# Target attention pooling: a PReLU scorer, masked softmax and weighted key sum

A Trainium2 kernel in raw Bass, and a series of changes to it. Each change is traced through the code, then its result is given.

The kernel walks 128 tiles of 16 batch rows of 200 keys each, a tile's keys laid out as 128 partitions by 25 columns, in unrolled steps of four phases. TensorE transposes a tile's keys in seven batches through PSUM banks `trP`; ScalarE and VectorE move them into one of two halves of `keysT`, and TensorE multiplies that half by per-row weights which GpSimd builds. ScalarE adds the bias, VectorE applies the PReLU, and TensorE scores into `scoreP`; after every fourth tile the logits are masked and normalised, and the probabilities return in key layout through a DRAM scratch. Five steps behind, VectorE multiplies the first `JV` key columns of a tile while TensorE pools the remainder into `partP`, and both partial sums meet in `pooledP`. Ordering between engines is by counting semaphores, whose awaited values in the loop are computed from the tile, group or round number, except for the constant waits on `zeroed` and `consts_done`.

## The reference

~~~python
import numpy as np
import jax
import jax.numpy as jnp
def _softmax(x, axis=-1):
    return jax.nn.softmax(x, axis=axis)
def _gelu(x):
    return jax.nn.gelu(x, approximate=True)
def _silu(x):
    return jax.nn.silu(x)
def _sigmoid(x):
    return jax.nn.sigmoid(x)
def _layernorm(x, axis=-1, eps=1e-05):
    m = jnp.mean(x, axis=axis, keepdims=True)
    v = jnp.var(x, axis=axis, keepdims=True)
    return (x - m) / jnp.sqrt(v + eps)
def _scatter_add(tgt, idx, src, axis=0):
    return tgt.at[idx].add(src)
def _segment_sum(src, seg, n):
    return jax.ops.segment_sum(src, seg, n)
kernel_name = 'mk_rec_standalone_d1_rec_r8_ef249e'
def setup_inputs(seed: int=0):
    np.random.seed(seed)
    _w = jnp.asarray
    def _rec_inputs():
        import jax
        import jax.numpy as jnp
        _rk = jax.random.key(seed)
        r_q = -9.80646e-05 + 1.00041 * jax.random.normal(jax.random.fold_in(_rk, 1), (2048, 128), jnp.float32)
        r_k = -9.97791e-05 + 0.999858 * jax.random.normal(jax.random.fold_in(_rk, 2), (2048, 200, 128), jnp.float32)
        r_mask = jax.random.randint(jax.random.fold_in(_rk, 3), (2048, 200), 0, 2, jnp.int32)
        return (r_q, r_k, r_mask)
    r_q, r_k, r_mask = _rec_inputs()
    def _L0_rec_setup():
        import jax, jax.numpy as jnp
        import numpy as np
        B, L, D, H = (512, 200, 128, 64)
        NEG = -1000000000.0
        key = jax.random.key(seed)
        ks = jax.random.split(key, 6)
        q = jax.random.normal(ks[0], (B, D), dtype=jnp.float32)
        k = jax.random.normal(ks[1], (B, L, D), dtype=jnp.float32)
        mask = jax.random.randint(ks[2], (B, L), 0, 2, dtype=jnp.int32)
        W1 = jax.random.normal(ks[3], (4 * D, H), dtype=jnp.float32) * (1.0 / np.sqrt(4 * D))
        b1 = jnp.zeros((H,), dtype=jnp.float32)
        alpha = jnp.full((1,), 0.25, dtype=jnp.float32)
        W2 = jax.random.normal(ks[4], (H, 1), dtype=jnp.float32) * (1.0 / np.sqrt(H))
        b2 = jnp.zeros((1,), dtype=jnp.float32)
        return {'q': q, 'k': k, 'mask': mask, 'W1': W1, 'b1': b1, 'alpha': alpha, 'W2': W2, 'b2': b2}
    _L0_rec_all = _L0_rec_setup()
    _L0_rec_in = {k: v for k, v in _L0_rec_all.items() if k in ('W1', 'b1', 'alpha', 'W2', 'b2')}
    del _L0_rec_all
    return {'r_q': r_q, 'r_k': r_k, 'r_mask': r_mask, 'L0_rec_W1': _L0_rec_in['W1'], 'L0_rec_b1': _L0_rec_in['b1'], 'L0_rec_alpha': _L0_rec_in['alpha'], 'L0_rec_W2': _L0_rec_in['W2'], 'L0_rec_b2': _L0_rec_in['b2']}
def reference(r_q, r_k, r_mask, L0_rec_W1, L0_rec_b1, L0_rec_alpha, L0_rec_W2, L0_rec_b2):
    import jax
    import jax.numpy as jnp
    def _L0_rec_ref(q, k, mask, W1, b1, alpha, W2, b2):
        import jax, jax.numpy as jnp
        import numpy as np
        B, L, D, H = (512, 200, 128, 64)
        NEG = -1000000000.0
        qe = jnp.broadcast_to(q[:, None, :], k.shape)
        feat = jnp.concatenate([qe, k, qe - k, qe * k], axis=-1)
        h = feat @ W1 + b1
        h = jnp.where(h >= 0, h, alpha[0] * h)
        a = (h @ W2 + b2)[..., 0]
        a = jnp.where(mask == 0, jnp.float32(NEG), a)
        w = jax.nn.softmax(a, axis=-1)
        return jnp.einsum('bl,bld->bd', w, k)
    y = _L0_rec_ref(r_q, r_k, r_mask, L0_rec_W1, L0_rec_b1, L0_rec_alpha, L0_rec_W2, L0_rec_b2)
    return y
_drawn_inputs = setup_inputs
def setup_inputs(seed=0):
    import zlib
    import numpy as np
    out = dict(_drawn_inputs(seed))
    spreads = {'L0_rec_b1': (0.0, 0.275)}
    factors = {}
    for name, (base, spread) in spreads.items():
        noise = np.random.default_rng([zlib.crc32(name.encode()), seed]).standard_normal(out[name].shape)
        drawn = base * np.exp(spread * noise) if base else spread * noise
        out[name] = jnp.asarray(drawn.astype(out[name].dtype))
    for name, factor in factors.items():
        out[name] = (out[name] * factor).astype(out[name].dtype)
    return out
~~~

## The kernel

This version passes the check below.

~~~python
from contextlib import ExitStack
import concourse.bass as bass
from concourse import mybir
F32 = mybir.dt.float32
I32 = mybir.dt.int32
ALU = mybir.AluOpType
ACT = mybir.ActivationFunctionType
AX_X = mybir.AxisListType.X
P = 128
B, L, D, H = 2048, 200, 128, 64
SUB = 16
KP = P // SUB
J = L // KP
TILES = B // SUB
GT = 4
GB = GT * SUB
GROUPS = TILES // GT
SLOTS = 8
LAG = 5
PAIRS = SUB // 2
PHASES = 4
BATCH = 4
BATCHES = [(j, min(j + BATCH, J)) for j in range(0, J, BATCH)]
NB = len(BATCHES)
QUADS = 4
QP = P // QUADS
HALF_Q = QP // 2
NEG = -1000000000.0
JV = 13
POOL_CUTS = [JV] + [JV + (J - JV) * q // (PHASES - 1) for q in range(PHASES)]
EVEN, ODD = (NB + 1) // 2, NB // 2
def ge(eng, sem, value):
    if not isinstance(value, int) or value > 0:
        eng.wait_ge(sem, value)
def run_steps(eng, step):
    for s in range(SLOTS):
        step(0, s)
    with eng.Fori(1, TILES // SLOTS - 1) as it:
        for s in range(SLOTS):
            step(it, s)
    for n in range(TILES - SLOTS, TILES + LAG + 1):
        step(n // SLOTS, n % SLOTS)
def tile_at(it, s, back=0):
    at = s - back
    return it * SLOTS + at, at % SLOTS, it * (SLOTS // GT) + at // GT, at % GT
def round_of(it, s, back=0):
    return it + (s - back) // SLOTS
def inside(n, least, end):
    return not isinstance(n, int) or least <= n < end
def attention_pooling(nc, r_q, r_k, r_mask, W1, b1, alpha, W2, b2, out):
    k_tiles = r_k.rearrange("(n b) (i j) d -> n (b i) (j d)", b=SUB, i=KP)
    mask_rows = r_mask.rearrange("(g s c w) l -> g c s w l", s=GT, c=QUADS, w=SUB // QUADS)
    out_rows = out.rearrange("(g s p) d -> g p s d", s=GT, p=SUB)
    probs_dram = nc.dram_tensor("probs_scratch", [2, P, L], F32, kind="Internal").ap()
    probs_tiles = probs_dram.rearrange("x (c h s w) (i j) -> x h s c (w i) j", c=QUADS, h=2, s=GT, i=KP)[:, 0]
    with ExitStack() as ctx:
        def sb(name, shape, dt=F32):
            return ctx.enter_context(nc.sbuf_tensor(name, shape, dt))
        def ps(name, shape):
            return ctx.enter_context(nc.psum_tensor(name, shape, F32))
        def sem(name):
            return ctx.enter_context(nc.semaphore(name))
        keys = sb("keys", [P, SLOTS, J * D])
        keysT = sb("keysT", [P, 2, J * P])
        weff = sb("weff", [P, 2, SUB, H])
        weff_q = sb("weff_q", [P, SUB, H])
        hidden = sb("hidden", [P, 2, PAIRS // 2, L])
        act = sb("act", [P, 2, PAIRS // 2, L])
        masks = sb("masks", [P, 2, L], I32)
        masked = sb("masked", [P, 2, L], I32)
        logits = sb("logits", [P, L])
        expd = sb("expd", [P, L])
        probs = sb("probs", [P, 2, L])
        probs_k = sb("probs_k", [P, 2, GT, J])
        pool_w = sb("pool_w", [P, 2, J - JV, SUB])
        parts = sb("parts", [P, 2, D])
        products = sb("products", [P, JV * D])
        parts_v = sb("parts_v", [P, 2, D])
        pooled = sb("pooled", [SUB, 2, GT * D])
        neg_max = sb("neg_max", [P, 1])
        exp_sum = sb("exp_sum", [P, 1])
        inv_sum = sb("inv_sum", [P, 1])
        ident = sb("ident", [P, P])
        own_b = sb("own_b", [P, SUB])
        quad_b = sb("quad_b", [P, SUB])
        neg = sb("neg", [P, L])
        q_sb = sb("q_sb", [P, B // P, D])
        qT = sb("qT", [P, B])
        w1 = sb("w1", [P, 4, H])
        wq_f = sb("wq_f", [P, H])
        wk_f = sb("wk_f", [P, H])
        wp_f = sb("wp_f", [P, H])
        wsum = sb("wsum", [P, 2, H])
        al = sb("al", [P, 1])
        sgn2 = sb("sgn2", [P, 1])
        sgn = sb("sgn", [P, 1])
        b1c = sb("b1c", [P, 1])
        b1s = sb("b1s", [P, 1])
        b2c = sb("b2c", [P, 1])
        w2c = sb("w2c", [P, 1])
        w2win = sb("w2win", [P, 2 * HALF_Q - 2])
        bias = sb("bias", [P, B // 2])
        trP = [ps(f"trP{x}", [P, BATCH * P]) for x in range(2)]
        hP = [ps(f"hP{x}", [P, 512]) for x in range(2)]
        scoreP = ps("scoreP", [P, 512])
        partP = ps("partP", [P, 512])
        pooledP = ps("pooledP", [P, 512])
        keys_in = [sem(f"keys_in{x}") for x in range(SLOTS)]
        mask_in = [sem(f"mask_in{x}") for x in range(2)]
        params_in = sem("params_in")
        consts_done = sem("consts_done")
        consts_base = sem("consts_base")
        zeroed = sem("zeroed")
        fold = sem("fold")
        qT_trans = sem("qT_trans")
        qT_done = sem("qT_done")
        bias_mm = sem("bias_mm")
        setup_done = sem("setup_done")
        trans_done = sem("trans_done")
        keysT_even = sem("keysT_even")
        keysT_odd = sem("keysT_odd")
        products_done = sem("products_done")
        parts_v_done = sem("parts_v_done")
        weffq_done = sem("weffq_done")
        weff_done = sem("weff_done")
        main_done = sem("main_done")
        hidden_done = sem("hidden_done")
        act_done = sem("act_done")
        score_done = sem("score_done")
        logits_read = sem("logits_read")
        mask_ready = sem("mask_ready")
        logits_masked = sem("logits_masked")
        max_done = sem("max_done")
        exp_done = sem("exp_done")
        inv_done = sem("inv_done")
        probs_done = sem("probs_done")
        probs_out = sem("probs_out")
        probs_in = [sem(f"probs_in{x}") for x in range(2 * GT)]
        poolw_done = sem("poolw_done")
        part_done = sem("part_done")
        parts_done = sem("parts_done")
        pooled_done = sem("pooled_done")
        pooled_moved = sem("pooled_moved")
        out_done = [sem(f"out_done{x}") for x in range(2)]
        PARAMS = 9 * 16
        CONSTS = 4 + QUADS + 2
        block = ctx.enter_context(nc.Block())
        @block.sync
        def _(sp):
            def load_keys(n, s):
                sp.dma_start(keys[:, s, :], k_tiles[n]).then_inc(keys_in[s], 16)
            def load_mask(g, x):
                for c in range(QUADS):
                    sp.dma_start(masks[QP * c:QP * c + HALF_Q, x, :],
                                 mask_rows[g, c]).then_inc(mask_in[x], 16)
            sp.dma_start(w1[:], W1.rearrange("(c p) h -> p c h", p=P)).then_inc(params_in, 16)
            sp.dma_start(al[:], alpha.rearrange("(a b) -> a b", b=1).broadcast_to([P, 1])).then_inc(params_in, 16)
            sp.dma_start(b2c[:], b2.rearrange("(a b) -> a b", b=1).broadcast_to([P, 1])).then_inc(params_in, 16)
            for r in range(2):
                sp.dma_start(b1c[H * r:H * r + H, :], b1.rearrange("(a b) -> a b", b=1)).then_inc(params_in, 16)
                sp.dma_start(w2c[H * r:H * r + H, :], W2).then_inc(params_in, 16)
            q_v = r_q.rearrange("(t p) d -> p t d", p=P)
            load_keys(0, 0)
            for h in range(2):
                sp.dma_start(q_sb[:, 8 * h:8 * h + 8, :], q_v[:, 8 * h:8 * h + 8, :]).then_inc(params_in, 16)
            for n in range(1, SLOTS):
                load_keys(n, n)
                if n == 2:
                    sp.wait_ge(zeroed, 1)
                    load_mask(0, 0)
                    load_mask(1, 1)
            def step(it, s):
                n = tile_at(it, s)[0]
                if s % GT == 2 and inside(n, GT, TILES - GT):
                    g, x = tile_at(it, s)[2] + 1, (s // GT + 1) % 2
                    ge(sp, mask_ready, g - 1)
                    sp.wait_ge(zeroed, 1)
                    load_mask(g, x)
                if inside(n, LAG, TILES - SLOTS + LAG):
                    ge(sp, products_done, n - LAG + 1)
                    ge(sp, part_done, n - LAG + 1)
                    load_keys(n - LAG + SLOTS, (s - LAG) % SLOTS)
                if (s - LAG - 1) % GT == GT - 1 and inside(n, LAG + GT, TILES + LAG + 1):
                    g, x = tile_at(it, s, LAG + 1)[2], (s - LAG - 1) % SLOTS // GT
                    ge(sp, pooled_moved, g + 1)
                    sp.dma_start(out_rows[g], pooled[:, x, :].rearrange("p (s d) -> p s d", s=GT)
                                 ).then_inc(out_done[x], 16)
            run_steps(sp, step)
            for x in range(2):
                sp.wait_ge(out_done[x], 16 * (GROUPS // 2))
        @block.gpsimd
        def _(pool):
            g_ = nc.gpsimd
            g_.memset(ident[:], 0.0).then_inc(consts_base, 1)
            g_.memset(own_b[:], 1.0).then_inc(consts_base, 1)
            g_.memset(quad_b[:], 0.0).then_inc(consts_base, 1)
            g_.memset(neg[:], NEG).then_inc(consts_done, 1)
            pool.wait_ge(consts_base, 3)
            g_.affine_select(out=ident[:], in_=ident[:], compare_op=ALU.not_equal, fill=1.0, base=0,
                             pattern=[[-1, P]], channel_multiplier=1).then_inc(consts_done, 1)
            g_.affine_select(out=own_b[:], in_=own_b[:], compare_op=ALU.is_ge, fill=0.0, base=0,
                             pattern=[[-KP, SUB]], channel_multiplier=1).then_inc(consts_base, 1)
            pool.wait_ge(consts_base, 4)
            g_.affine_select(out=own_b[:], in_=own_b[:], compare_op=ALU.is_ge, fill=0.0, base=KP - 1,
                             pattern=[[KP, SUB]], channel_multiplier=-1).then_inc(consts_done, 1)
            for c in range(QUADS):
                if c:
                    pool.wait_ge(consts_base, 4 + c)
                g_.affine_select(out=quad_b[:], in_=quad_b[:], compare_op=ALU.not_equal, fill=1.0,
                                 base=-QP * c, pattern=[[-1, SUB]], channel_multiplier=1
                                 ).then_inc(consts_base if c < QUADS - 1 else consts_done, 1)
            pool.wait_ge(setup_done, 1)
            def weights(n, x):
                if isinstance(n, int):
                    q_n = qT[:, n * SUB:(n + 1) * SUB]
                else:
                    q_n = qT[:, bass.ds(n * SUB, SUB)]
                ge(pool, weff_done, n)
                g_.tensor_tensor(weff_q[:], q_n.unsqueeze(2).broadcast_to([P, SUB, H]),
                                 wp_f[:].unsqueeze(1).broadcast_to([P, SUB, H]), ALU.mult
                                 ).then_inc(weffq_done, 1)
                ge(pool, weffq_done, n + 1)
                ge(pool, main_done, (n - 1) * PHASES)
                g_.tensor_tensor(weff[:, x, :, :], weff_q[:], wk_f[:].unsqueeze(1).broadcast_to([P, SUB, H]),
                                 ALU.add).then_inc(weff_done, 1)
            weights(0, 0)
            def step(it, s):
                n = tile_at(it, s)[0]
                if inside(n, LAG, TILES + LAG):
                    m, ms, _, sg = tile_at(it, s, LAG)
                    x = ms // GT % 2
                    pool.wait_ge(probs_in[GT * x + sg], (round_of(it, s, LAG) + 1) * 16)
                    ge(pool, part_done, m - 1)
                    g_.tensor_tensor(pool_w[:, ms % 2, :, :],
                                     probs_k[:, x, sg, JV:J].unsqueeze(2).broadcast_to([P, J - JV, SUB]),
                                     own_b[:].unsqueeze(1).broadcast_to([P, J - JV, SUB]), ALU.mult
                                     ).then_inc(poolw_done, 1)
                if inside(n, 0, TILES - 1):
                    weights(n + 1, (s + 1) % 2)
            run_steps(pool, step)
        @block.scalar
        def _(act_e):
            a_ = nc.scalar
            act_e.wait_ge(setup_done, 1)
            def hidden_pairs(n, s, q):
                ge(act_e, main_done, n * PHASES + q + 1)
                for k in range(2):
                    u = 2 * q + k
                    a, v = u // (PAIRS // 2), u % (PAIRS // 2)
                    if v == 0:
                        ge(act_e, act_done, 2 * n + a - 1)
                    if isinstance(n, int):
                        bias_u = bias[:, n * PAIRS + u:n * PAIRS + u + 1]
                    else:
                        bias_u = bias[:, bass.ds(n * PAIRS + u, 1)]
                    a_.activation(hidden[:, a, v, :], hP[q % 2][:, k * L:(k + 1) * L], ACT.Identity,
                                  bias=bias_u).then_inc(hidden_done, 1)
            def move_batch(n, s, b):
                if b == 0:
                    ge(act_e, main_done, (n - 1) * PHASES)
                ge(act_e, trans_done, n * NB + b + 1)
                j0, j1 = BATCHES[b]
                a_.activation(keysT[:, s % 2, j0 * P:j1 * P], trP[(s * NB + b) % 2][:, 0:(j1 - j0) * P],
                              ACT.Copy).then_inc(keysT_even, 1)
            for b in range(0, NB, 2):
                move_batch(0, 0, b)
            def step(it, s):
                n = tile_at(it, s)[0]
                if inside(n, LAG + 1, TILES + LAG + 1):
                    m, ms, _, _ = tile_at(it, s, LAG + 1)
                    ge(act_e, part_done, m + 1)
                    ge(act_e, pooled_done, m - 1)
                    a_.activation(parts[:, ms % 2, :], partP[:, 0:D], ACT.Copy).then_inc(parts_done, 1)
                for q in range(PHASES):
                    if inside(n, 0, TILES - 1):
                        move_batch(n + 1, (s + 1) % SLOTS, 2 * q)
                    scored = s % GT == 0 and inside(n, GT, TILES + 1)
                    g, x = tile_at(it, s, GT)[2], (s // GT + 1) % 2
                    if q == 2 and scored:
                        ge(act_e, poolw_done, (g - 1) * GT)
                        ge(act_e, products_done, (g - 1) * GT)
                        ge(act_e, probs_done, g + 1)
                        act_e.dma_start(probs_dram[x], probs[:, x, :]).then_inc(probs_out, 16)
                    t = q + 1 if s % GT == 1 else 0
                    if (q == 3 and scored) or (t in range(1, GT) and inside(n, GT, TILES + GT)):
                        g, x = tile_at(it, s, GT)[2], (s // GT + 1) % 2
                        if t == 0:
                            ge(act_e, probs_out, (g + 1) * 16)
                        act_e.dma_start(probs_k[:, x, t, :], probs_tiles[x, t]
                                        ).then_inc(probs_in[GT * x + t], 16)
                    if q == 1 and scored:
                        ge(act_e, max_done, g + 1)
                        ge(act_e, probs_done, g)
                        a_.activation(expd[:], logits[:], ACT.Exp, bias=neg_max[:], accum_out=exp_sum[:]
                                      ).then_inc(exp_done, 1)
                    if inside(n, 0, TILES):
                        hidden_pairs(n, s, q)
                    if q == 2 and (s - LAG - 1) % GT == GT - 1 and inside(n, LAG + GT, TILES + LAG + 1):
                        _, ms, g, _ = tile_at(it, s, LAG + 1)
                        x = ms // GT % 2
                        ge(act_e, pooled_done, (g + 1) * GT)
                        ge(act_e, out_done[x], round_of(it, s, LAG + 1) * 16)
                        a_.activation(pooled[:, x, :], pooledP[0:SUB, :], ACT.Copy).then_inc(pooled_moved, 1)
            run_steps(act_e, step)
        @block.vector
        def _(dve):
            v_ = nc.vector
            v_.memset(scoreP[:], 0.0)
            v_.memset(partP[:], 0.0)
            v_.memset(w2win[:], 0.0).then_inc(fold, 1)
            v_.memset(masks[:].rearrange("p a l -> p (a l)"), 0).then_inc(zeroed, 1)
            dve.wait_ge(params_in, PARAMS)
            v_.tensor_scalar(sgn2[:], al[:], 1.0, 2.0, ALU.is_le, ALU.mult).then_inc(fold, 1)
            v_.tensor_tensor(wsum[:, 0, :], w1[:, 0, :], w1[:, 2, :], ALU.add).then_inc(fold, 1)
            v_.tensor_tensor(wsum[:, 1, :], w1[:, 1, :], w1[:, 2, :], ALU.subtract).then_inc(fold, 1)
            dve.wait_ge(fold, 4)
            v_.tensor_scalar(sgn[:], sgn2[:], 1.0, None, ALU.subtract).then_inc(fold, 1)
            dve.wait_ge(fold, 5)
            v_.tensor_scalar(wq_f[:], wsum[:, 0, :], sgn[:], None, ALU.mult)
            v_.tensor_scalar(wk_f[:], wsum[:, 1, :], sgn[:], None, ALU.mult)
            v_.tensor_scalar(wp_f[:], w1[:, 3, :], sgn[:], None, ALU.mult)
            v_.tensor_scalar(b1s[:], b1c[:], sgn[:], None, ALU.mult)
            for r in range(2):
                v_.tensor_scalar(w2win[H * r:H * r + H, HALF_Q - 2 + r:HALF_Q - 1 + r],
                                 w2c[H * r:H * r + H, :], sgn[H * r:H * r + H, :], None, ALU.mult
                                 ).then_inc(fold, 1)
            for t in range(B // P // BATCH):
                dve.wait_ge(qT_trans, t + 1)
                v_.tensor_copy(qT[:, t * BATCH * P:(t + 1) * BATCH * P], trP[t % 2][:]).then_inc(qT_done, 1)
            for c in range(2):
                dve.wait_ge(bias_mm, c + 1)
                v_.tensor_scalar(bias[:, c * 512:(c + 1) * 512], hP[c][:], b1s[:], None, ALU.add
                                 ).then_inc(fold, 1)
            dve.wait_ge(fold, 9)
            dve.wait_ge(consts_done, 4)
            v_.tensor_copy(sgn2[:], sgn[:]).then_inc(setup_done, 1)
            def move_batch(n, s, b):
                if b == 1:
                    ge(dve, main_done, (n - 1) * PHASES)
                ge(dve, trans_done, n * NB + b + 1)
                j0, j1 = BATCHES[b]
                v_.tensor_copy(keysT[:, s % 2, j0 * P:j1 * P], trP[(s * NB + b) % 2][:, 0:(j1 - j0) * P]
                               ).then_inc(keysT_odd, 1)
            def activate(n, s, a):
                ge(dve, hidden_done, (2 * n + a + 1) * (PAIRS // 2))
                ge(dve, score_done, 2 * n + a - 1)
                h_ = hidden[:, a, :, :].rearrange("p v l -> p (v l)")
                v_.scalar_tensor_tensor(act[:, a, :, :].rearrange("p v l -> p (v l)"), h_, al[:], h_,
                                        ALU.mult, ALU.max).then_inc(act_done, 1)
            def mask_scores(g, x):
                ge(dve, score_done, (g + 1) * (2 * GT))
                ge(dve, exp_done, g)
                v_.tensor_scalar(logits[:].rearrange("p (i j) -> p j i", i=KP),
                                 scoreP[:, 0:L].rearrange("p (j i) -> p j i", i=KP), b2c[:], None, ALU.add
                                 ).then_inc(logits_read, 1)
                dve.wait_ge(consts_done, 1)
                ge(dve, logits_read, g + 1)
                ge(dve, mask_ready, g + 1)
                v_.copy_predicated(logits[:], masked[:, x, :], neg[:]).then_inc(logits_masked, 1)
                ge(dve, logits_masked, g + 1)
                v_.tensor_reduce(neg_max[:], logits[:], AX_X, ALU.max, negate=True).then_inc(max_done, 1)
            def normalise(g, x):
                ge(dve, exp_done, g + 1)
                v_.reciprocal(inv_sum[:], exp_sum[:]).then_inc(inv_done, 1)
                ge(dve, inv_done, g + 1)
                ge(dve, probs_out, (g - 1) * 16)
                v_.tensor_scalar(probs[:, x, :], expd[:], inv_sum[:], None, ALU.mult).then_inc(probs_done, 1)
            for b in range(1, NB, 2):
                move_batch(0, 0, b)
            def multiply(it, s):
                m, ms, _, sg = tile_at(it, s, LAG)
                x = ms // GT
                dve.wait_ge(probs_in[GT * x + sg], (round_of(it, s, LAG) + 1) * 16)
                dve.wait_ge(keys_in[ms], (round_of(it, s, LAG) + 1) * 16)
                ge(dve, parts_v_done, m)
                v_.tensor_tensor(products[:].rearrange("p (j d) -> p j d", d=D),
                                 keys[:, ms, 0:JV * D].rearrange("p (j d) -> p j d", d=D),
                                 probs_k[:, x, sg, 0:JV].unsqueeze(2).broadcast_to([P, JV, D]), ALU.mult
                                 ).then_inc(products_done, 1)
            def add_products(m, ms):
                ge(dve, products_done, m + 1)
                ge(dve, pooled_done, m - 1)
                v_.tensor_reduce(parts_v[:, ms % 2, :], products[:].rearrange("p (j d) -> p d j", d=D),
                                 AX_X, ALU.add).then_inc(parts_v_done, 1)
            def step(it, s):
                n = tile_at(it, s)[0]
                scored = s % GT == 0 and inside(n, GT, TILES + 1)
                g, x = tile_at(it, s, GT)[2], (s // GT + 1) % 2
                for q in range(PHASES):
                    if 2 * q + 1 < NB and inside(n, 0, TILES - 1):
                        move_batch(n + 1, (s + 1) % SLOTS, 2 * q + 1)
                    if q == 0 and scored:
                        mask_scores(g, x)
                    if inside(n, LAG, TILES + LAG):
                        if q == (2 if scored else 0):
                            multiply(it, s)
                        if q == 2 and not scored:
                            add_products(*tile_at(it, s, LAG)[:2])
                    if q == 1 and scored:
                        normalise(g, x)
                    if q % 2 and inside(n, 0, TILES):
                        activate(n, s, q // 2)
                    if q == 2 and s % GT == 1 and inside(n, 0, TILES):
                        dve.wait_ge(mask_in[s // GT], (it + 1) * (16 * QUADS))
                        ge(dve, logits_masked, tile_at(it, s)[2] - 1)
                        v_.tensor_scalar(masked[:, s // GT, :], masks[:, s // GT, :], 0, None, ALU.is_equal
                                         ).then_inc(mask_ready, 1)
                    if q == 3 and scored and inside(n, LAG, TILES + LAG):
                        add_products(*tile_at(it, s, LAG)[:2])
            run_steps(dve, step)
        @block.tensor
        def _(pe):
            t_ = nc.tensor
            pe.wait_ge(params_in, PARAMS)
            pe.wait_ge(consts_done, 4)
            for t in range(B // P):
                if t % BATCH == 0 and t >= 2 * BATCH:
                    pe.wait_ge(qT_done, t // BATCH - 1)
                mm = t_.transpose(trP[t // BATCH % 2][:, t % BATCH * P:(t % BATCH + 1) * P], q_sb[:, t, :],
                                  ident[:])
                if t % BATCH == BATCH - 1:
                    mm.then_inc(qT_trans, 1)
            pe.wait_ge(fold, 7)
            pe.wait_ge(qT_done, B // P // BATCH)
            for c in range(2):
                for r in range(2):
                    mm = t_.matmul(hP[c][H * r:H * r + H, :], wq_f[:],
                                   qT[:, 1024 * c:1024 * (c + 1)].rearrange("p (n c a r) -> p r n a c", c=QUADS, a=2, r=2)[:, r],
                                   start=True, stop=True)
                mm.then_inc(bias_mm, 1)
            def transpose_batch(n, s, rnd, b):
                if b == 0:
                    pe.wait_ge(keys_in[s], (rnd + 1) * 16)
                if b == 0:
                    ge(pe, keysT_odd, n * ODD)
                elif b == 1 or b % 2 == 0:
                    ge(pe, keysT_even, n * EVEN + b // 2)
                else:
                    ge(pe, keysT_odd, n * ODD + b // 2)
                j0, j1 = BATCHES[b]
                for j in range(j0, j1):
                    mm = t_.transpose(trP[(s * NB + b) % 2][:, (j - j0) * P:(j - j0 + 1) * P],
                                      keys[:, s, j * D:(j + 1) * D], ident[:])
                mm.then_inc(trans_done, 1)
            def first_layer(n, s, q):
                if q == 0:
                    ge(pe, keysT_even, (n + 1) * EVEN)
                    ge(pe, keysT_odd, (n + 1) * ODD)
                    ge(pe, weff_done, n + 1)
                ge(pe, hidden_done, 2 * (n * PHASES + q - 1))
                kT = keysT[:, s % 2, :].rearrange("p (j c) -> p j c", j=J)
                for k in range(2):
                    for r in range(2):
                        b = 4 * (2 * (q % 2) + k) + 2 * (q // 2) + r
                        mm = t_.matmul(hP[q % 2][H * r:H * r + H, k * L:(k + 1) * L], weff[:, s % 2, b, :],
                                       kT[:, :, b * KP:(b + 1) * KP], start=True, stop=True)
                mm.then_inc(main_done, 1)
            def second_layer(n, s, g, a):
                ge(pe, act_done, 2 * n + a + 1)
                if s % GT == 0 and a == 0:
                    ge(pe, logits_read, g)
                t = 2 * (s % GT) + a
                for c in range(QUADS):
                    mm = t_.matmul(scoreP[QP * c:QP * c + HALF_Q, 0:L],
                                   w2win[:, HALF_Q - 2 - 2 * t:2 * HALF_Q - 2 - 2 * t],
                                   act[:, a, c, :], start=(t == 0), stop=(t == 2 * GT - 1))
                mm.then_inc(score_done, 1)
            def pool_keys(m, ms, q):
                if q == 1:
                    ge(pe, poolw_done, m + 1)
                    ge(pe, parts_done, m)
                for j in range(POOL_CUTS[q], POOL_CUTS[q + 1]):
                    c = (j - JV) % QUADS
                    mm = t_.matmul(partP[QP * c:QP * c + SUB, 0:D], pool_w[:, ms % 2, j - JV, :],
                                   keys[:, ms, j * D:(j + 1) * D], start=(j - JV < QUADS),
                                   stop=(j + QUADS >= J))
                if q == PHASES - 1:
                    mm.then_inc(part_done, 1)
            def add_parts(m, ms, g):
                ge(pe, parts_done, m + 1)
                if ms % GT == 0:
                    ge(pe, pooled_moved, g)
                sums = pooledP[0:SUB, (ms % GT) * D:(ms % GT + 1) * D]
                t_.matmul(sums, quad_b[:], parts[:, ms % 2, :], start=True, stop=False)
                ge(pe, parts_v_done, m + 1)
                t_.matmul(sums, own_b[:], parts_v[:, ms % 2, :], start=False, stop=True
                          ).then_inc(pooled_done, 1)
            pe.wait_ge(setup_done, 1)
            for b in range(NB):
                transpose_batch(0, 0, 0, b)
            def step(it, s):
                n = tile_at(it, s)[0]
                for q in range(PHASES):
                    if inside(n, 0, TILES - 1):
                        for b in range(2 * q, min(2 * q + 2, NB)):
                            transpose_batch(n + 1, (s + 1) % SLOTS, round_of(it, s, -1), b)
                    if q == 1 and inside(n, 1, TILES + 1):
                        second_layer(n - 1, (s - 1) % SLOTS, tile_at(it, s, 1)[2], 1)
                    if q == 3 and inside(n, 0, TILES):
                        second_layer(n, s, tile_at(it, s)[2], 0)
                    if inside(n, 0, TILES):
                        first_layer(n, s, q)
                    if q == 1 and inside(n, LAG + 1, TILES + LAG + 1):
                        add_parts(*tile_at(it, s, LAG + 1)[:3])
                    if q > 0 and inside(n, LAG, TILES + LAG):
                        pool_keys(n - LAG, (s - LAG) % SLOTS, q)
            run_steps(pe, step)
_INS = ["r_q", "r_k", "r_mask", "L0_rec_W1", "L0_rec_b1", "L0_rec_alpha", "L0_rec_W2", "L0_rec_b2"]
def kernel(**inputs):
    import numpy as np
    import concourse.bacc as bacc
    from concourse.bass_utils import run_bass_kernel_spmd
    nc = bacc.Bacc("TRN2", target_bir_lowering=False, num_devices=1)
    arrays, args = {}, []
    for name in _INS:
        a = np.ascontiguousarray(inputs[name])
        arrays[f"in_{name}"] = a
        args.append(nc.dram_tensor(f"in_{name}", a.shape, mybir.dt.from_np(a.dtype), kind="ExternalInput").ap())
    args.append(nc.dram_tensor("out_rows", (B, D), F32, kind="ExternalOutput").ap())
    attention_pooling(nc, *args)
    r = run_bass_kernel_spmd(nc, [arrays], core_ids=[0])
    return r.results[0]["out_rows"]
~~~

## The check

Each version is built for the chip and then run in the instruction-level simulator with its race detector on. The run must end, and the outputs must be finite and agree with the reference within bounds. A version can fail by a data race (a PSUM bank conflict among them), a semaphore race, a deadlock, NaN or inf, wrong values, a read of memory that it has not written, or a refusal by the build. The simulator fills memory that was never written with NaN and refuses most reads of bytes that still belong to an earlier tile.

## Change 1, to the kernel above

~~~diff
--- before.py
+++ after.py
@@ -26,9 +26,11 @@
 QP = P // QUADS
 HALF_Q = QP // 2
 NEG = -1000000000.0
-JV = 13
+JV = 10
 POOL_CUTS = [JV] + [JV + (J - JV) * q // (PHASES - 1) for q in range(PHASES)]
-EVEN, ODD = (NB + 1) // 2, NB // 2
+BANK = [0, 1, 2, 0, 1, 2, 1]
+BY_VECTOR = [6]
+BY_SCALAR = [b for b in range(NB) if b not in BY_VECTOR]
 def ge(eng, sem, value):
     if not isinstance(value, int) or value > 0:
         eng.wait_ge(sem, value)
@@ -100,7 +102,7 @@
         w2c = sb("w2c", [P, 1])
         w2win = sb("w2win", [P, 2 * HALF_Q - 2])
         bias = sb("bias", [P, B // 2])
-        trP = [ps(f"trP{x}", [P, BATCH * P]) for x in range(2)]
+        trP = [ps(f"trP{x}", [P, BATCH * P]) for x in range(3)]
         hP = [ps(f"hP{x}", [P, 512]) for x in range(2)]
         scoreP = ps("scoreP", [P, 512])
         partP = ps("partP", [P, 512])
@@ -117,8 +119,8 @@
         bias_mm = sem("bias_mm")
         setup_done = sem("setup_done")
         trans_done = sem("trans_done")
-        keysT_even = sem("keysT_even")
-        keysT_odd = sem("keysT_odd")
+        keysT_scalar = sem("keysT_scalar")
+        keysT_vector = sem("keysT_vector")
         products_done = sem("products_done")
         parts_v_done = sem("parts_v_done")
         weffq_done = sem("weffq_done")
@@ -256,13 +258,13 @@
                     a_.activation(hidden[:, a, v, :], hP[q % 2][:, k * L:(k + 1) * L], ACT.Identity,
                                   bias=bias_u).then_inc(hidden_done, 1)
             def move_batch(n, s, b):
-                if b == 0:
+                if b == BY_SCALAR[0]:
                     ge(act_e, main_done, (n - 1) * PHASES)
                 ge(act_e, trans_done, n * NB + b + 1)
                 j0, j1 = BATCHES[b]
-                a_.activation(keysT[:, s % 2, j0 * P:j1 * P], trP[(s * NB + b) % 2][:, 0:(j1 - j0) * P],
-                              ACT.Copy).then_inc(keysT_even, 1)
-            for b in range(0, NB, 2):
+                a_.activation(keysT[:, s % 2, j0 * P:j1 * P], trP[BANK[b]][:, 0:(j1 - j0) * P],
+                              ACT.Copy).then_inc(keysT_scalar, 1)
+            for b in BY_SCALAR:
                 move_batch(0, 0, b)
             def step(it, s):
                 n = tile_at(it, s)[0]
@@ -273,7 +275,9 @@
                     a_.activation(parts[:, ms % 2, :], partP[:, 0:D], ACT.Copy).then_inc(parts_done, 1)
                 for q in range(PHASES):
                     if inside(n, 0, TILES - 1):
-                        move_batch(n + 1, (s + 1) % SLOTS, 2 * q)
+                        for b in BY_SCALAR:
+                            if b // 2 == q:
+                                move_batch(n + 1, (s + 1) % SLOTS, b)
                     scored = s % GT == 0 and inside(n, GT, TILES + 1)
                     g, x = tile_at(it, s, GT)[2], (s // GT + 1) % 2
                     if q == 2 and scored:
@@ -335,12 +339,12 @@
             dve.wait_ge(consts_done, 4)
             v_.tensor_copy(sgn2[:], sgn[:]).then_inc(setup_done, 1)
             def move_batch(n, s, b):
-                if b == 1:
+                if b == BY_VECTOR[0]:
                     ge(dve, main_done, (n - 1) * PHASES)
                 ge(dve, trans_done, n * NB + b + 1)
                 j0, j1 = BATCHES[b]
-                v_.tensor_copy(keysT[:, s % 2, j0 * P:j1 * P], trP[(s * NB + b) % 2][:, 0:(j1 - j0) * P]
-                               ).then_inc(keysT_odd, 1)
+                v_.tensor_copy(keysT[:, s % 2, j0 * P:j1 * P], trP[BANK[b]][:, 0:(j1 - j0) * P]
+                               ).then_inc(keysT_vector, 1)
             def activate(n, s, a):
                 ge(dve, hidden_done, (2 * n + a + 1) * (PAIRS // 2))
                 ge(dve, score_done, 2 * n + a - 1)
@@ -365,7 +369,7 @@
                 ge(dve, inv_done, g + 1)
                 ge(dve, probs_out, (g - 1) * 16)
                 v_.tensor_scalar(probs[:, x, :], expd[:], inv_sum[:], None, ALU.mult).then_inc(probs_done, 1)
-            for b in range(1, NB, 2):
+            for b in BY_VECTOR:
                 move_batch(0, 0, b)
             def multiply(it, s):
                 m, ms, _, sg = tile_at(it, s, LAG)
@@ -387,8 +391,10 @@
                 scored = s % GT == 0 and inside(n, GT, TILES + 1)
                 g, x = tile_at(it, s, GT)[2], (s // GT + 1) % 2
                 for q in range(PHASES):
-                    if 2 * q + 1 < NB and inside(n, 0, TILES - 1):
-                        move_batch(n + 1, (s + 1) % SLOTS, 2 * q + 1)
+                    if inside(n, 0, TILES - 1):
+                        for b in BY_VECTOR:
+                            if b // 2 == q:
+                                move_batch(n + 1, (s + 1) % SLOTS, b)
                     if q == 0 and scored:
                         mask_scores(g, x)
                     if inside(n, LAG, TILES + LAG):
@@ -431,21 +437,20 @@
             def transpose_batch(n, s, rnd, b):
                 if b == 0:
                     pe.wait_ge(keys_in[s], (rnd + 1) * 16)
-                if b == 0:
-                    ge(pe, keysT_odd, n * ODD)
-                elif b == 1 or b % 2 == 0:
-                    ge(pe, keysT_even, n * EVEN + b // 2)
-                else:
-                    ge(pe, keysT_odd, n * ODD + b // 2)
+                last = [x for x in range(-NB, b) if BANK[x % NB] == BANK[b]][-1]
+                by = BY_VECTOR if last % NB in BY_VECTOR else BY_SCALAR
+                tile = n if last >= 0 else n - 1
+                ge(pe, keysT_vector if by is BY_VECTOR else keysT_scalar,
+                   tile * len(by) + by.index(last % NB) + 1)
                 j0, j1 = BATCHES[b]
                 for j in range(j0, j1):
-                    mm = t_.transpose(trP[(s * NB + b) % 2][:, (j - j0) * P:(j - j0 + 1) * P],
+                    mm = t_.transpose(trP[BANK[b]][:, (j - j0) * P:(j - j0 + 1) * P],
                                       keys[:, s, j * D:(j + 1) * D], ident[:])
                 mm.then_inc(trans_done, 1)
             def first_layer(n, s, q):
                 if q == 0:
-                    ge(pe, keysT_even, (n + 1) * EVEN)
-                    ge(pe, keysT_odd, (n + 1) * ODD)
+                    ge(pe, keysT_scalar, (n + 1) * len(BY_SCALAR))
+                    ge(pe, keysT_vector, (n + 1) * len(BY_VECTOR))
                     ge(pe, weff_done, n + 1)
                 ge(pe, hidden_done, 2 * (n * PHASES + q - 1))
                 kT = keysT[:, s % 2, :].rearrange("p (j c) -> p j c", j=J)
~~~

The change spreads key transposes over three trP banks chosen by BANK, gives ScalarE every move into keysT but batch 6, and lowers JV to 10. Two things are to be checked: whether each wait in transpose_batch covers the last move out of the bank it overwrites, and whether the keysT_scalar and keysT_vector counts awaited in first_layer cover all seven batches of the tile.

`BANK` puts batches 0 and 3 in bank 0, batches 1, 4 and 6 in bank 1, and batches 2 and 5 in bank 2. For b = 0, 1, 2 of tile n, `last` resolves to batches 3, 6, 5 of tile n-1; for b = 3, 4, 5, 6 it resolves to batches 0, 1, 2, 4 of tile n. ScalarE's queue is strict FIFO and gives `keysT_scalar` six increments per tile, batch 0 to batch 5. The awaited values 6n-2, 6n, 6n+1, 6n+2, 6n+3 and 6n+5 are exactly those moves; b = 1 awaits `keysT_vector` at n, batch 6 of tile n-1. At n = 0 the three non-positive waits drop out, and `pe.wait_ge(setup_done, 1)` already follows the `qT` copies. Both movers read `trP[BANK[b]]`, the bank written.

`first_layer` awaits 6(n+1) and n+1: six ScalarE moves and one VectorE move for every tile through n, hence all seven batches. TensorE transposes batch 2q and, where it exists, batch 2q+1 in phase q and the movers take them in that phase, so none of these waits looks ahead. The PSUM tensors number exactly eight banks.

Verdict: it passes the check.

Result: the version passed the check.

## Change 2, on top of change 1

~~~diff
--- before.py
+++ after.py
@@ -26,7 +26,7 @@
 QP = P // QUADS
 HALF_Q = QP // 2
 NEG = -1000000000.0
-JV = 10
+JV = 13
 POOL_CUTS = [JV] + [JV + (J - JV) * q // (PHASES - 1) for q in range(PHASES)]
 BANK = [0, 1, 2, 0, 1, 2, 1]
 BY_VECTOR = [6]
@@ -339,7 +339,7 @@
             dve.wait_ge(consts_done, 4)
             v_.tensor_copy(sgn2[:], sgn[:]).then_inc(setup_done, 1)
             def move_batch(n, s, b):
-                if b == BY_VECTOR[0]:
+                if b == 1:
                     ge(dve, main_done, (n - 1) * PHASES)
                 ge(dve, trans_done, n * NB + b + 1)
                 j0, j1 = BATCHES[b]
@@ -406,13 +406,13 @@
                         normalise(g, x)
                     if q % 2 and inside(n, 0, TILES):
                         activate(n, s, q // 2)
+                    if q == 3 and scored and inside(n, LAG, TILES + LAG):
+                        add_products(*tile_at(it, s, LAG)[:2])
                     if q == 2 and s % GT == 1 and inside(n, 0, TILES):
                         dve.wait_ge(mask_in[s // GT], (it + 1) * (16 * QUADS))
                         ge(dve, logits_masked, tile_at(it, s)[2] - 1)
                         v_.tensor_scalar(masked[:, s // GT, :], masks[:, s // GT, :], 0, None, ALU.is_equal
                                          ).then_inc(mask_ready, 1)
-                    if q == 3 and scored and inside(n, LAG, TILES + LAG):
-                        add_products(*tile_at(it, s, LAG)[:2])
             run_steps(dve, step)
         @block.tensor
         def _(pe):
@@ -499,16 +499,16 @@
                     if inside(n, 0, TILES - 1):
                         for b in range(2 * q, min(2 * q + 2, NB)):
                             transpose_batch(n + 1, (s + 1) % SLOTS, round_of(it, s, -1), b)
-                    if q == 1 and inside(n, 1, TILES + 1):
-                        second_layer(n - 1, (s - 1) % SLOTS, tile_at(it, s, 1)[2], 1)
-                    if q == 3 and inside(n, 0, TILES):
-                        second_layer(n, s, tile_at(it, s)[2], 0)
                     if inside(n, 0, TILES):
                         first_layer(n, s, q)
                     if q == 1 and inside(n, LAG + 1, TILES + LAG + 1):
                         add_parts(*tile_at(it, s, LAG + 1)[:3])
                     if q > 0 and inside(n, LAG, TILES + LAG):
                         pool_keys(n - LAG, (s - LAG) % SLOTS, q)
+                    if q == 0 and inside(n, 1, TILES + 1):
+                        second_layer(n - 1, (s - 1) % SLOTS, tile_at(it, s, 1)[2], 1)
+                    if q == 3 and inside(n, 0, TILES):
+                        second_layer(n, s, tile_at(it, s)[2], 0)
             run_steps(pe, step)
 _INS = ["r_q", "r_k", "r_mask", "L0_rec_W1", "L0_rec_b1", "L0_rec_alpha", "L0_rec_W2", "L0_rec_b2"]
 def kernel(**inputs):
~~~

The change sets JV to 13, ties VectorE's main_done wait in move_batch to batch 1, moves add_products within the step, and reorders second_layer on TensorE. Two things are to be checked: whether VectorE's write of batch 6 into keysT is ordered after the first_layer matmuls that read that half, and whether each act_done wait in second_layer can be met from its new place.

`BY_VECTOR` is `[6]`, so VectorE never calls `move_batch` with b equal to 1, and its `main_done` wait is not issued. What remains is `ge(dve, trans_done, n * NB + b + 1)`, which for batch 6 is 7n+7. TensorE transposes that batch only after awaiting `keysT_scalar` at 6n+5, the move of batch 4 of tile n. ScalarE's batch 0 of that tile stands earlier in its FIFO queue and awaits `main_done` at 4(n-1), which counts all four phases of tiles 0 to n-2. Tile n-2 is the previous user of this `keysT` half, so the write stays ordered through that chain.

`second_layer` for tile n-1, a = 1, now ends phase 0 of step n and awaits `act_done` 2n. VectorE supplies it in phase 3 of step n-1 from matmuls already issued. The call for tile n, a = 0, ends phase 3 and awaits 2n+1, from VectorE's phase 1, which needs `hidden_done` 8n+4, hence `first_layer` phases 0 and 1. Neither waits on later TensorE work. The moved `add_products` excludes its neighbour by q, so its issue order is unchanged.

Verdict: it passes the check.

Result: the version passed the check.

## Change 3, to the kernel above

~~~diff
--- before.py
+++ after.py
@@ -26,7 +26,7 @@
 QP = P // QUADS
 HALF_Q = QP // 2
 NEG = -1000000000.0
-JV = 13
+JV = 10
 POOL_CUTS = [JV] + [JV + (J - JV) * q // (PHASES - 1) for q in range(PHASES)]
 EVEN, ODD = (NB + 1) // 2, NB // 2
 def ge(eng, sem, value):
~~~

The change lowers JV from 13 to 10, so VectorE multiplies ten key columns per tile and TensorE pools the other fifteen. Two things are to be checked: whether POOL_CUTS and the slices of products and pool_w cover each of the J columns exactly once, and whether the start and stop flags in pool_keys open and close one accumulation per quadrant of partP.

With `JV` at 10, `POOL_CUTS` becomes [10, 10, 15, 20, 25], so phases 1, 2 and 3 of `pool_keys` run columns 10-14, 15-19 and 20-24. VectorE's product reads `keys[:, ms, 0:JV * D]` and `probs_k[:, x, sg, 0:JV]`, columns 0-9. GpSimd fills `pool_w` from `probs_k[:, x, sg, JV:J]`, fifteen columns, and TensorE reads it at `j - JV`, 0 to 14. `products` and `pool_w` are sized by the same names. Ten and fifteen columns meet at column 10 without gap or overlap and total 25.

The flag `start=(j - JV < QUADS)` holds for columns 10, 11, 12, 13, which go to quadrants 0, 1, 2, 3. The flag `stop=(j + QUADS >= J)` holds for 21, 22, 23, 24, in quadrants 3, 0, 1, 2. The Trainium skill's page "PSUM — Partial Sum Buffer" says that a starting matmul clears written-bits only on its bank and the quadrants it writes, so four sums may stand open together. All starts lie in phase 1 behind `ge(pe, parts_done, m)`, and `part_done` rides on column 24, the last matmul.

Verdict: it passes the check.

Result: the version passed the check.

## Change 4, on top of change 1

~~~diff
--- before.py
+++ after.py
@@ -26,7 +26,7 @@
 QP = P // QUADS
 HALF_Q = QP // 2
 NEG = -1000000000.0
-JV = 10
+JV = 16
 POOL_CUTS = [JV] + [JV + (J - JV) * q // (PHASES - 1) for q in range(PHASES)]
 BANK = [0, 1, 2, 0, 1, 2, 1]
 BY_VECTOR = [6]
~~~

The change raises JV from 10 to 16, so VectorE multiplies sixteen key columns per tile and TensorE pools nine. Two things are to be checked: whether the first matmul into each quadrant of partP carries start and follows the parts_done wait when POOL_CUTS gives three columns per phase, and whether products and the other SBUF tensors still fit in a partition.

With `JV` at 16, `POOL_CUTS` becomes [16, 16, 19, 22, 25], three columns in each of phases 1 to 3. `start=(j - JV < QUADS)` marks columns 16, 17, 18 and 19, for quadrants 0 to 3, so quadrant 3 opens in phase 2. Its matmul still follows `ge(pe, parts_done, m)`, which TensorE passed in phase 1 of the same step. Only ScalarE's copy into `parts` reads `partP` in the loop, and it awaits `part_done` m+1, attached to column 24 in phase 3. So nothing reads the bank between the `parts_done` wait and column 24, the stretch in which quadrant 3 may still hold its old sum beside new ones. Stops fall on columns 21 to 24, quadrants 1, 2, 3 and 0, one each.

`products` grows from 5120 to 8192 bytes per partition and `pool_w` shrinks from 1920 to 1152. `keys` takes 102400 and `keysT` 25600; with every other SBUF tensor the sum is 200160 bytes. The Trainium skill's page "SBUF — State Buffer" gives about 208 KiB usable per partition, 212992 bytes, so the allocation fits. VectorE's columns 0-15 and TensorE's 16-24 cover all 25.

Verdict: it passes the check.

Result: the version passed the check.

## Change 5, on top of change 4

~~~diff
--- before.py
+++ after.py
@@ -26,7 +26,7 @@
 QP = P // QUADS
 HALF_Q = QP // 2
 NEG = -1000000000.0
-JV = 16
+JV = 13
 POOL_CUTS = [JV] + [JV + (J - JV) * q // (PHASES - 1) for q in range(PHASES)]
 BANK = [0, 1, 2, 0, 1, 2, 1]
 BY_VECTOR = [6]
@@ -444,7 +444,7 @@
                    tile * len(by) + by.index(last % NB) + 1)
                 j0, j1 = BATCHES[b]
                 for j in range(j0, j1):
-                    mm = t_.transpose(trP[BANK[b]][:, (j - j0) * P:(j - j0 + 1) * P],
+                    mm = t_.transpose(trP[(s * NB + b) % 2][:, (j - j0) * P:(j - j0 + 1) * P],
                                       keys[:, s, j * D:(j + 1) * D], ident[:])
                 mm.then_inc(trans_done, 1)
             def first_layer(n, s, q):
~~~

The change sets JV to 13 and makes transpose_batch choose its trP bank by the parity of s * NB + b, while both move_batch functions keep BANK[b]. Two things are to be checked: whether each move_batch reads the trP bank into which that batch was transposed, and whether the keysT_scalar and keysT_vector waits in transpose_batch protect the bank it now overwrites.

`trP[(s * NB + b) % 2]` puts tile 0's batches 0, 2, 4, 6 into trP0 and 1, 3, 5 into trP1. `move_batch` still reads `trP[BANK[b]]`: trP2 for batches 2 and 5, trP0 for batch 3. Writer and reader agree for batches 0 and 1 and part at batch 2; trP2 is read though no line writes it.

The waits in `transpose_batch` are still derived from `BANK`. For b = 2 of tile 0, `last` is -2, batch 5 of tile -1, and the value is -1 * 6 + 5 + 1 = 0, which `ge` drops. TensorE therefore finishes batch 0 in trP0, raises `trans_done` to 1, transposes batch 1 into trP1 and goes straight on to write columns 8-11 into trP0. ScalarE's move of batch 0, released by `trans_done` at 1, may be reading trP0 then, and no semaphore orders the two.

This pair is met before the wrong-bank read, since batch 0's move precedes batch 2's on ScalarE. The Trainium skill's page "PSUM — Partial Sum Buffer" calls such overlap in one bank and quadrant a hardware error in which colliding reads return wrong data, so a run on a chip is at risk too.

Verdict: it fails with a data race.

Result: the version failed with a data race.

~~~text
PsumBankConflict: PSUM bank conflict (core 0): Activation READ(trP0) and the earlier PE WRITE(trP0) both use PSUM bank 0, partitions 0-31, and nothing orders them: the earlier instruction is PE instruction #32 and engine Activation is only synchronized with PE instructions through #24. Two engines may not access one 2048-byte PSUM bank within the same 32-partition quadrant at the same time, reads included and whether or not their bytes overlap (here partitions 0-127 on PE and 0-127 on Activation): the bank is one single-ported RAM per partition and the hardware does not arbitrate. On trn2 the NEFF runs to completion and NRT reports TRAINIUM_NC_ERROR_TYPE_PSUM_COLLISION (NRT_EXEC_COMPLETED_WITH_ERR, code 1004), a colliding read can return corrupted data and a colliding Activation or DVE write is mostly dropped; measured for every pairing of a PE write, an Activation read or write and a DVE read or write in one block, clean across quadrants and across banks. Order the two with a semaphore wait, or put them on different banks. (neuron-cc's scheduler fences such pairs, in a pass concourse does not run; Tile serializes the accesses to each PSUM bank.)
[cut]
~~~
